# A change to a kernel

A Trainium2 kernel in raw Bass. Each change is traced through the code before it is run; then its result is given, and at the end why.

## The inputs

The reference program's inputs, by name, type and shape:

~~~text
x: float32 [16, 128, 256]
ctx_2048: float32 [16, 128, 256]
mask_Bx1xSxS_fk0: float32 [16, 1, 128, 128]
g_xattn: float32 [2]
g_ffn: float32 [2]
L0_xattn_theta_w: float32 [64, 128]
L0_xattn_theta_b: float32 [64]
L0_xattn_phi_w: float32 [64, 128]
L0_xattn_phi_b: float32 [64]
L0_xattn_g_w: float32 [64, 128]
L0_xattn_g_b: float32 [64]
L0_xattn_ln_gamma: float32 [64, 256]
L0_xattn_ln_beta: float32 [64, 256]
L0_xattn_out_w: float32 [128, 64]
L0_xattn_out_b: float32 [128]
L0_ffn_gate_w: float32 [64, 256]
L0_ffn_w_gate: float32 [64, 256, 176]
L0_ffn_w_up: float32 [64, 256, 176]
L0_ffn_w_down: float32 [64, 176, 256]
L0_ffn_sw_gate: float32 [256, 352]
L0_ffn_sw_up: float32 [256, 352]
L0_ffn_sw_down: float32 [352, 256]
L1_xattn_Wq: float32 [256, 256]
L1_xattn_Wk: float32 [256, 256]
L1_xattn_Wv: float32 [256, 256]
L1_xattn_Wo: float32 [256, 256]
L1_xattn_gate: float32 [1, 32, 1, 1]
L1_ffn_gate_weight: float32 [8, 256]
L1_ffn_w1: float32 [8, 256, 256]
L1_ffn_w2: float32 [8, 256, 256]
~~~

## The kernel

This version passes the check below. Parts that the changes do not touch are left out, as marked.

~~~python
import concourse.bass as bass
from concourse import mybir
from contextlib import ExitStack
import numpy as np
F32 = mybir.dt.float32
BF16 = mybir.dt.bfloat16
U32 = mybir.dt.uint32
I32 = mybir.dt.int32
ACT = mybir.ActivationFunctionType
ALU = mybir.AluOpType
AX = mybir.AxisListType
P = 128
B, S, H = 16, 128, 256
TOK = B * S
HC = H // P
LAT = 64
E1, K1, I1, CAP1 = 64, 6, 176, 32
SLOTS1 = E1 * CAP1
# ... lines 19 to 21 left out
ROW = H + E1
# ... lines 23 to 28 left out
F32_MIN = float(np.finfo(np.float32).min)
SKIP = 1.0e6
W1 = 4
R2 = 4
class Count:
    def __init__(self):
        self.n = 0
    def one(self):
        self.n += 1
        return 1
    def restart(self):
        n, self.n = self.n, 0
        return n
def rsqrt(nc, dve, done, count, y, v, half, t):
# ... lines 43 to 45 left out
    vec.tensor_scalar(y.bitcast(I32), t.bitcast(I32), -1.0, float(RSQRT_MAGIC), ALU.mult, ALU.add).then_inc(done, count.one())
# ... lines 47 to 54 left out
def build(nc, x, ctx, ctxT, mask, gates, theta_w, theta_b, phi_w, phi_b, g_w, g_b, gamma, beta, out_w, out_b,
# ... lines 56 to 60 left out
    with ExitStack() as whole:
        def sb(name, shape, dt=F32, where=whole):
            return where.enter_context(nc.sbuf_tensor(name, shape, dt))
# ... lines 64 to 66 left out
        X = sb("X", [P, B, H])
# ... lines 68 to 71 left out
        iota_e = sb("iota_e", [P, E1])
        idx1f = sb("idx1f", [P, B])
        idx1 = sb("idx1", [P, B], U32)
        rs_t, rs_h = sb("rs_t", [P, W1]), sb("rs_h", [P, W1])
        zrow = sb("zrow", [P, ROW])
        shared = sb("shared", [P, B * 3 * H], BF16)
        parts = shared[:, :].rearrange("p (j k h) -> p j k h", k=3, h=H)
        slot_g = sb("slot_g", [P, B], U32)
        wt2 = sb("wt2", [P, B])
        iota_t = sb("iota_t", [P, P])
        onehot = [sb(f"onehot{p}", [P, SLOTS1 // P, P], BF16) for p in range(2)]
        dve_done, pool_done = sem("dve_done"), sem("pool_done")
        one_ready = sem("one_ready")
        pe_passed, pool_passed = sem("pe_passed"), sem("pool_passed")
        consts_in, zero_made, zero_out = sem("consts_in"), sem("zero_made"), sem("zero_out")
        tanh_made, hgate_made, shared_in = sem("tanh_made"), sem("hgate_made"), sem("shared_in")
        def which_slots(nc, pool, count, p):
            for j in range(SLOTS1 // P):
                nc.gpsimd.tensor_scalar(onehot[p][:, j, :], iota_t[:, :], idx1f[:, j:j + 1], None, ALU.is_equal).then_inc(pool_done, count.one())
            pool.wait_ge(pool_done, count.n)
            nc.gpsimd.tensor_scalar(iota_t[:, :], iota_t[:, :], float(P), None, ALU.add).then_inc(pool_done, count.one())
            pool.wait_ge(pool_done, count.n)
            pool.sem_inc(one_ready, 1)
        phase12 = ExitStack()
        wgu_sb = [sb(f"wgu{r}", [P, 4, HC, 2 * I1], where=phase12) for r in range(R2)]
        wd_sb = [sb(f"wd{r}", [I1H, 4, 2, H], where=phase12) for r in range(R2)]
        experts_in = [sem(f"experts_in{r}") for r in range(R2)]
        down_in = [sem(f"down_in{r}") for r in range(R2)]
# ... lines 100 to 107 stand in the diff
            gam, bet = (sb(n, [LAT, H], where=ph) for n in ("gam", "bet"))
            ow, ob = sb("ow", [LAT, P], where=ph), sb("ob", [P, 1], where=ph)
            mean64 = sb("mean64", [LAT, LAT], where=ph)
# ... lines 111 to 119 stand in the diff
            prT = [sb(f"prT{p}", [P, 2, H], where=ph) for p in range(W1)]
            hh = [sb(f"hh{p}", [LAT, H], where=ph) for p in range(W1)]
            row = sb("row", [P, W1, ROW], where=ph)
            xT = [sb(f"xT{p}", [P, HC, P], where=ph) for p in range(W1)]
            sg = [sb(f"sg{p}", [P, 3, P], where=ph) for p in range(W1)]
            st = sb("st", [P, W1, 6], where=ph)
            mv = sb("mv", [P, W1, 2], where=ph)
            mvv = sb("mvv", [P, W1], where=ph)
            rstd = sb("rstd", [P, W1], where=ph)
            st2 = sb("st2", [LAT, W1, 2], where=ph)
            nmax = sb("nmax", [P, W1, 2], where=ph)
            psm = sb("psm", [P, W1, 2], where=ph)
            rin = sb("rin", [P, W1, 2], where=ph)
            t8 = sb("t8", [P, W1, 8], where=ph)
# ... lines 134 to 140 stand in the diff
            cumc = sb("cumc", [P, W1, E1], BF16, where=ph)
# ... lines 142 to 148 stand in the diff
            bank_a = [pb[2 * p] for p in range(W1)]
            bank_b = [pb[2 * p + 1] for p in range(W1)]
            NIT = B // W1
            with nc.Block() as block:
                @block.sync
                def _(sp):
                    def load_batches(it):
                        sp.dma_start(X[:, bass.ds(it * W1, W1), :], x[:, bass.ds(it * W1, W1), :]).then_inc(s["x_in"], 16)
                        sp.dma_start(CX[:, bass.ds(it * W1, W1), :], ctx[:, bass.ds(it * W1, W1), :]).then_inc(s["x_in"], 16)
                    load_batches(0)
                    for dst, src in ((phw, phi_w), (thw, theta_w), (gw, g_w), (thb, theta_b), (phb, phi_b), (idn, ident),
                                     (gam, gamma), (bet, beta), (ow, out_w), (ob, out_b), (upr, upper)):
                        sp.dma_start(dst[:, :], src).then_inc(consts_in, 16)
                    sp.dma_start(gb[:, :, :], g_b.rearrange("(a c l) -> a c l", a=1, c=1).to_broadcast([P, 2, LAT])).then_inc(consts_in, 16)
                    sp.dma_start(tanh_g[:, :], gates.rearrange("(a n) -> a n", a=1).to_broadcast([P, 4])).then_inc(consts_in, 16)
                    sp.dma_start(g1w[:, :, :], gate1_w).then_inc(shared_in, 16)
                    sp.dma_start(sgu[:, :, :], sw_gu).then_inc(shared_in, 16)
                    sp.dma_start(sdn[:, 0:2, :], sw_d[0:2 * P, :].rearrange("(c p) n -> p c n", p=P)).then_inc(shared_in, 16)
                    sp.dma_start(sdn[0:IS - 2 * P, 2, :], sw_d[2 * P:IS, :]).then_inc(shared_in, 16)
                    def store_rows(it):
                        for p in range(W1):
                            sp.wait_ge(s["row_ready"], it * W1 + p + 1)
                            sp.dma_start(rows1[bass.ds((it * W1 + p) * P, P), :], row[:, p, :]).then_inc(row_out[p], 16)
                    for p in range(W1):
                        sp.sem_inc(row_out[p], 16)
                    for r in range(R2):
                        sp.dma_start(wgu_sb[r][:, :, :, :], w_gu[:, 4 * r:4 * r + 4, :, :]).then_inc(experts_in[r], 16)
                        sp.dma_start(wd_sb[r][:, :, :, :], w_d[:, 4 * r:4 * r + 4, :, :]).then_inc(down_in[r], 16)
                    with sp.Fori(0, NIT - 1) as it:
                        sp.wait_ge(s["x_in"], it * 32 + 32)
                        load_batches(it + 1)
                        store_rows(it)
                    sp.wait_ge(zero_made, 2)
                    sp.dma_start(rows1[TOK:TOK + 1, :], zrow[0:1, :]).then_inc(zero_out, 16)
                    sp.dma_start(youts[SLOTS2:SLOTS2 + 1, :], zrow[0:1, 0:H]).then_inc(zero_out, 16)
                    for c in range(SLOTS2 // P):
                        sp.dma_start(rows2[c * P:(c + 1) * P, :], zrow[:, 0:H]).then_inc(zero_out, 16)
                    store_rows(NIT - 1)
                    sp.wait_ge(zero_out, 16 * (2 + SLOTS2 // P))
                    for p in range(W1):
                        sp.wait_ge(row_out[p], 16 * (NIT + 1))
                @block.gpsimd
                def _(pool):
                    gp, did = nc.gpsimd, Count()
# ... lines 193 to 200 stand in the diff
                    pool.wait_ge(pool_done, did.n)
# ... lines 202 to 207 stand in the diff
                    sc = nc.scalar
                    act.wait_ge(consts_in, CONSTS1)
                    sc.activation(tanh_g[:, :], tanh_g[:, :], ACT.Tanh).then_inc(tanh_made, 1)
                    with act.Fori(0, NIT) as it:
                        for p in range(W1):
                            act.wait_ge(s["pt_ready"], it * W1 + p + 1)
                            sc.activation(th[p][:, 0:H], bank_a[p][0:LAT, 0:H], ACT.Identity, bias=phb[:, 0:1])
                            sc.activation(th[p][:, H:2 * H], bank_a[p][0:LAT, H:2 * H], ACT.Identity, bias=thb[:, 0:1]).then_inc(s["pt_sb"], 1)
                        for p in range(W1):
                            act.wait_ge(s["nm_ready"], it * W1 + p + 1)
                            for c in range(2):
                                last = sc.activation(pr[p][:, c, :], bank_a[p][:, c * H:(c + 1) * H], ACT.Exp,
                                                     bias=nmax[:, p, c:c + 1], accum_out=psm[:, p, c:c + 1])
                            last.then_inc(s["p_ready"], 1)
                        for p in range(W1):
                            act.wait_ge(s["ptr_ready"], it * W1 + p + 1)
                            sc.activation(prT[p][:, :, :], bank_b[p][:, :], ACT.Copy).then_inc(s["prT_sb"], 1)
                        for p in range(W1):
                            act.wait_ge(s["hn_ready"], it * W1 + p + 1)
                            sc.activation(hh[p][:, :], hh[p][:, :], ACT.Relu).then_inc(s["h_ready"], 1)
                        for p in range(W1):
                            act.wait_ge(s["xt_ready"], it * W1 + p + 1)
                            sc.activation(xT[p][:, :, :], bank_a[p][:, 0:H], ACT.Copy).then_inc(s["xT_sb"], 1)
                        for p in range(W1):
                            act.wait_ge(s["lnm_ready"], it * W1 + p + 1)
                            sc.activation(ex[:, p, :], bank_b[p][:, 448:512], ACT.Exp, bias=nmax[:, p, 0:1],
                                          accum_out=psm[:, p, 0:1]).then_inc(s["e_ready"], 1)
                        for p in range(W1):
                            act.wait_ge(s["gu_ready"], it * W1 + p + 1)
                            sc.activation(sg[p][:, 0:2, :], bank_a[p][:, 0:256], ACT.Silu)
                            sc.activation(sg[p][0:96, 2, :], bank_a[p][0:96, 256:384], ACT.Silu).then_inc(s["sg_ready"], 1)
                @block.vector
                def _(dve):
                    v, did = nc.vector, Count()
                    def norm_stats(src, p):
                        v.bn_stats(st[:, p, :], src).then_inc(dve_done, did.one())
                        dve.wait_ge(dve_done, did.n)
                        v.bn_aggr(mv[:, p, :], st[:, p, :]).then_inc(dve_done, did.one())
                        dve.wait_ge(dve_done, did.n)
                        v.tensor_scalar(mvv[:, p:p + 1], mv[:, p, 1:2], EPS, None, ALU.add).then_inc(dve_done, did.one())
                    v.memset(idx1f[:, :], 0.0).then_inc(dve_done, did.one())
                    dve.wait_ge(dve_done, did.n)
                    v.memset(cumc[:, :, :], 2.0 * CAP1).then_inc(dve_done, did.one())
                    dve.wait_ge(dve_done, did.n)
                    v.memset(before[:, 0, :], 0.0).then_inc(dve_done, did.one())
                    dve.wait_ge(dve_done, did.n)
                    for _ in range(W1):
                        dve.sem_inc(s["banks_free"], 1)
                    dve.wait_ge(zero_made, 2)
                    dve.wait_ge(dve_done, did.n)
                    dve.sem_inc(dve_done, -did.restart())
                    def norm_x(it):
                        dve.wait_ge(s["x_in"], it * 32 + 32)
                        for p in range(W1):
                            norm_stats(X[:, bass.ds(it * W1 + p, 1), :], p)
                        dve.wait_ge(dve_done, did.n)
                        rsqrt(nc, dve, dve_done, did, rstd[:, :], mvv[:, :], rs_h[:, :], rs_t[:, :])
# ... lines 265 to 273 stand in the diff
                        v.tensor_tensor(idx1f[:, :], idx1f[:, :], bank_b[p][:, 384:400], ALU.add).then_inc(dve_done, did.one())
                    def step(it, more):
# ... lines 276 to 286 stand in the diff
                            dve.wait_ge(dve_done, did.n)
                            for c in range(2):
                                v.tensor_scalar(pr[p][:, c, :], pr[p][:, c, :], rin[:, p, c:c + 1], None, ALU.mult).then_inc(dve_done, did.one())
                            dve.wait_ge(dve_done, did.n)
                            dve.sem_inc(s["pn_ready"], 1)
                        if more:
                            norm_x(it + 1)
                        for p in range(W1):
                            dve.wait_ge(s["tx_ready"], it * W1 + p + 1)
                            v.bn_stats(st[0:LAT, p, :], bank_a[p][0:LAT, 0:H]).then_inc(dve_done, did.one())
                            dve.wait_ge(dve_done, did.n)
                            v.bn_aggr(st2[:, p, :], st[0:LAT, p, :]).then_inc(dve_done, did.one())
                            dve.wait_ge(dve_done, did.n)
                            v.scalar_tensor_tensor(st2[:, p, 1:2], st2[:, p, 0:1], st2[:, p, 0:1], st2[:, p, 1:2], ALU.mult, ALU.add).then_inc(dve_done, did.one())
                            dve.wait_ge(dve_done, did.n)
                            dve.sem_inc(s["st2_ready"], 1)
                        for p in range(W1):
                            dve.wait_ge(s["mu_ready"], it * W1 + p + 1)
                            v.tensor_copy(mv[0:LAT, p, :], bank_a[p][0:LAT, H:H + 2]).then_inc(dve_done, did.one())
                        dve.wait_ge(dve_done, did.n)
                        v.tensor_tensor(mvv[0:LAT, :], mv[0:LAT, :, 0], mv[0:LAT, :, 0], ALU.mult).then_inc(dve_done, did.one())
                        dve.wait_ge(dve_done, did.n)
                        v.scalar_tensor_tensor(mvv[0:LAT, :], mv[0:LAT, :, 1], EPS, mvv[0:LAT, :], ALU.add, ALU.subtract).then_inc(dve_done, did.one())
                        dve.wait_ge(dve_done, did.n)
                        rsqrt(nc, dve, dve_done, did, rstd[0:LAT, :], mvv[0:LAT, :], rs_h[0:LAT, :], rs_t[0:LAT, :])
                        for p in range(W1):
                            v.scalar_tensor_tensor(hh[p][:, :], bank_a[p][0:LAT, 0:H], mv[0:LAT, p, 0:1], gam[:, :], ALU.subtract, ALU.mult).then_inc(dve_done, did.one())
                            if p:
                                v.scalar_tensor_tensor(hh[p - 1][:, :], hh[p - 1][:, :], rstd[0:LAT, p - 1:p], bet[:, :], ALU.mult, ALU.add).then_inc(s["hn_ready"], 1)
                            dve.wait_ge(dve_done, did.n)
                        v.scalar_tensor_tensor(hh[W1 - 1][:, :], hh[W1 - 1][:, :], rstd[0:LAT, W1 - 1:W1], bet[:, :], ALU.mult, ALU.add).then_inc(s["hn_ready"], 1)
                        for p in range(W1):
                            dve.wait_ge(s["w_ready"], it * W1 + p + 1)
                            xb = X[:, bass.ds(it * W1 + p, 1), :]
                            v.scalar_tensor_tensor(wx[p % 2][:, :], bank_b[p][:, 0:H], ob[:, 0:1], CX[:, bass.ds(it * W1 + p, 1), :].rearrange("p a h -> p (a h)"), ALU.add, ALU.add).then_inc(dve_done, did.one())
                            dve.wait_ge(dve_done, did.n)
                            v.scalar_tensor_tensor(xb.rearrange("p a h -> p (a h)"), wx[p % 2][:, :], tanh_g[:, 0:1], xb.rearrange("p a h -> p (a h)"), ALU.mult, ALU.add).then_inc(dve_done, did.one())
# ... lines 324 to 331 left out
                        for p in range(W1):
                            dve.wait_ge(s["lg_ready"], it * W1 + p + 1)
                            v.tensor_reduce(nmax[:, p, 0:1], bank_b[p][:, 448:512], axis=AX.X, op=ALU.max, negate=True).then_inc(s["lnm_ready"], 1)
                        for p in range(0, W1, 2):
                            two = slice(p, p + 2)
                            dve.wait_ge(s["e_ready"], it * W1 + p + 2)
                            v.reciprocal(rin[:, two, 0], psm[:, two, 0]).then_inc(dve_done, did.one())
                            dve.wait_ge(dve_done, did.n)
                            v.tensor_tensor(ex[:, two, :], ex[:, two, :], rin[:, two, 0:1].to_broadcast([P, 2, E1]), ALU.mult).then_inc(dve_done, did.one())
                            dve.wait_ge(dve_done, did.n)
                            v.max(t8[:, p, :], ex[:, p, :]).then_inc(dve_done, did.one())
                            v.max(t8[:, p + 1, :], ex[:, p + 1, :]).then_inc(dve_done, did.one())
                            dve.wait_ge(dve_done, did.n)
                            v.max_index(i8[:, p, :], t8[:, p, :], ex[:, p, :]).then_inc(dve_done, did.one())
                            v.max_index(i8[:, p + 1, :], t8[:, p + 1, :], ex[:, p + 1, :]).then_inc(dve_done, did.one())
                            dve.wait_ge(dve_done, did.n)
                            v.tensor_copy(i8f[:, two, :], i8[:, two, :]).then_inc(dve_done, did.one())
                            dve.wait_ge(dve_done, did.n)
                            for q in range(2):
                                v.tensor_tensor(eq[:, q, :, :], iota_e[:, :].unsqueeze(1).to_broadcast([P, K1, E1]),
                                                i8f[:, p + q, 0:K1].unsqueeze(2).to_broadcast([P, K1, E1]), ALU.is_equal).then_inc(dve_done, did.one())
                            dve.wait_ge(dve_done, did.n)
                            v.tensor_reduce(mf[:, :, :], eq[:, :, :, :].rearrange("p q k e -> p q e k"), axis=AX.X, op=ALU.add).then_inc(dve_done, did.one())
                            dve.wait_ge(dve_done, did.n)
                            v.tensor_tensor(row[:, two, H:ROW], ex[:, two, :], mf[:, :, :], ALU.mult).then_inc(dve_done, did.one())
                            v.tensor_copy(mb[:, two, :], mf[:, :, :]).then_inc(dve_done, did.one())
                            dve.wait_ge(dve_done, did.n)
                            for q in range(p, p + 2):
                                v.tensor_tensor(before[:, q + 1, :], before[:, q, :], mb[:, q, :], ALU.add).then_inc(dve_done, did.one())
                                dve.wait_ge(dve_done, did.n)
# ... lines 362 to 367 stand in the diff
                            dve.wait_ge(dve_done, did.n)
                            dve.sem_inc(s["hs_ready"], 1)
# ... lines 370 to 375 stand in the diff
                            xb = X[:, bass.ds(it * W1 + p, 1), :].rearrange("p a h -> p (a h)")
                            v.scalar_tensor_tensor(xb, bank_a[p][:, 0:H], tanh_g[:, 2:3], xb, ALU.mult, ALU.add).then_inc(dve_done, did.one())
                            dve.wait_ge(dve_done, did.n)
# ... lines 379 to 384 stand in the diff
                    dve.wait_ge(dve_done, did.n)
                    dve.sem_inc(dve_done, -did.restart())
# ... lines 387 to 394 stand in the diff
                    v.tensor_copy(idx1[:, :], idx1f[:, :]).then_inc(dve_done, did.one())
                    dve.wait_ge(dve_done, did.n)
                    dve.wait_ge(dve_done, did.n)
                    dve.sem_inc(dve_done, -did.restart())
                @block.tensor
                def _(pe):
                    t = nc.tensor
# ... lines 402 to 409 stand in the diff
                    with pe.Fori(0, NIT) as it:
                        for p in range(W1):
                            pe.wait_ge(s["banks_free"], it * W1 + p + 1)
                            pe.wait_ge(s["xn_ready"], it * W1 + p + 1)
                            t.matmul(bank_a[p][0:LAT, 0:H], phw[:, :], xn[p][:, :], start=True, stop=True)
                            t.matmul(bank_a[p][0:LAT, H:2 * H], thw[:, :], CX[:, bass.ds(it * W1 + p, 1), :].rearrange("p a h -> p (a h)"),
                                     start=True, stop=True).then_inc(s["pt_ready"], 1)
                            for c in range(2):
                                last = t.matmul(bank_b[p][:, c * LAT:(c + 1) * LAT], xn[p][:, c * P:(c + 1) * P], gw[:, :], start=True, stop=True)
                            last.then_inc(s["gxp_ready"], 1)
                        for p in range(W1):
                            pe.wait_ge(s["pt_sb"], it * W1 + p + 1)
                            for c in range(2):
# ... lines 423 to 430 stand in the diff
                                for tc in range(2):
                                    last = t.transpose(bank_b[p][:, c * H + tc * P:c * H + (tc + 1) * P], pr[p][:, tc, c * P:(c + 1) * P], idn[:, :])
                            last.then_inc(s["ptr_ready"], 1)
                        for p in range(W1):
                            pe.wait_ge(s["prT_sb"], it * W1 + p + 1)
                            for c in range(2):
                                last = t.matmul(bank_a[p][0:LAT, 0:H], gx[p][:, c, :], prT[p][:, c, :], start=c == 0, stop=c == 1)
                            last.then_inc(s["tx_ready"], 1)
                        for p in range(W1):
                            pe.wait_ge(s["st2_ready"], it * W1 + p + 1)
                            pe.sem_inc(pe_passed, 1)
                            t.matmul(bank_a[p][0:LAT, H:H + 2], mean64[:, :], st2[:, p, :], start=True, stop=True).then_inc(s["mu_ready"], 1)
                        for p in range(W1):
                            pe.wait_ge(s["h_ready"], it * W1 + p + 1)
                            t.matmul(bank_b[p][:, 0:H], ow[:, :], hh[p][:, :], start=True, stop=True).then_inc(s["w_ready"], 1)
                        for p in range(W1):
                            pe.wait_ge(s["xn2_ready"], it * W1 + p + 1)
                            for c in range(HC):
                                last = t.transpose(bank_a[p][:, c * P:(c + 1) * P], row[:, p, c * P:(c + 1) * P], idn[:, :])
                            last.then_inc(s["xt_ready"], 1)
                        pe.wait_ge(shared_in, 16 * 4)
                        for p in range(W1):
                            pe.wait_ge(s["xT_sb"], it * W1 + p + 1)
                            for c in range(HC):
                                last = t.matmul(bank_b[p][:, 448:512], xT[p][:, c, :], g1w[:, c, :], start=c == 0, stop=c == HC - 1)
                            last.then_inc(s["lg_ready"], 1)
                        for k, banks in enumerate((bank_a, bank_b)):
# ... lines 458 to 463 stand in the diff
                                                        start=c == 0, stop=c == HC - 1)
                                if k == 1:
                                    last.then_inc(s["gu_ready"], 1)
                        for p in range(W1):
                            pe.wait_ge(s["hs_ready"], it * W1 + p + 1)
                            pe.wait_ge(s["mb_ready"], it * W1 + p + 1)
                            t.matmul(bank_b[p][:, 448:512], upr[:, :], mb[:, p, :], start=True, stop=False)
                            t.matmul(bank_b[p][:, 448:512], ones_b[:, :], before[:, p, :], start=False, stop=True).then_inc(s["cum_ready"], 1)
                            for j, (o, m) in enumerate(ISC):
# ... lines 473 to 478 stand in the diff
            qrt = sb("qrt", [P, 4], where=ph)
            idxc = [sb(f"idxc{r}", [P, 1], U32, where=ph) for r in range(R2)]
            xs = [sb(f"xs{r}", [P, ROW], where=ph) for r in range(R2)]
            xsT = [sb(f"xsT{q}", [P, HC, P], where=ph) for q in range(2)]
            hm = [sb(f"hm{q}", [P, I1], where=ph) for q in range(2)]
            hT = [sb(f"hT{q}", [I1H, 2, P], where=ph) for q in range(2)]
            w4 = sb("w4", [P, 2, 4], where=ph)
            ws = sb("ws", [P, 2], where=ph)
            yy = [sb(f"yy{q}", [P, H], where=ph) for q in range(2)]
            slots_in = [sem(f"slots_in{r}") for r in range(R2)]
            names = ["slots_free", "st_ready", "xsT_sb", "ug_ready", "silu_ready", "hm_ready", "ht_ready", "hT_sb", "y_ready", "y_taken"]
            s = {n: sem("e_" + n) for n in names}
            NIT = N2 // R2
            def steps(eng, step):
                with eng.Fori(0, NIT - 1) as it:
                    for r in range(R2):
                        step(it, r, True, True)
                for r in range(R2):
                    step(NIT - 1, r, r < R2 - 1, r < R2 - 2)
            with nc.Block() as block:
                @block.sync
                def _(sp):
                    sp.dma_start(qrt[:, :], quarter).then_inc(consts_in, 16)
                    with sp.Fori(1, NIT) as it:
                        for r in range(R2):
                            sp.wait_ge(s["ug_ready"], (it - 1) * R2 + r + 1)
                            sp.dma_start(wgu_sb[r][:, :, :, :], w_gu[:, bass.ds((it * R2 + r) * 4, 4), :, :]).then_inc(experts_in[r], 16)
                            sp.wait_ge(s["y_ready"], (it - 1) * R2 + r + 1)
                            sp.dma_start(wd_sb[r][:, :, :, :], w_d[:, bass.ds((it * R2 + r) * 4, 4), :, :]).then_inc(down_in[r], 16)
                @block.gpsimd
                def _(pool):
                    gp, did = nc.gpsimd, Count()
                    for _ in range(R2):
                        pool.sem_inc(s["slots_free"], 1)
                    with pool.Fori(0, NIT) as it:
                        for r in range(R2):
                            pool.wait_ge(s["slots_free"], it * R2 + r + 1)
                            gp.tensor_copy(idxc[r][:, :], idx1[:, bass.ds(it * R2 + r, 1)]).then_inc(pool_done, did.one())
# ... lines 517 to 520 left out
                        pool.sem_inc(pool_done, -did.restart())
# ... lines 522 to 524 left out
                    pool.sem_inc(pool_done, -did.restart())
# ... lines 526 to 547 left out
                def _(dve):
# ... lines 549 to 562 left out
                    def step(it, r, has1, has2):
# ... lines 564 to 578 left out
                        if r == R2 - 1:
                            dve.wait_ge(dve_done, did.n)
                            dve.sem_inc(dve_done, -did.restart())
                    hidden(0, 0, 16)
                    dve.wait_ge(dve_done, did.n)
                    dve.sem_inc(dve_done, -did.restart())
# ... lines 585 to 630 left out
        with ExitStack() as ph:
# ... lines 632 to 639 left out
            xn = sb("xc", [P, H], where=ph)
# ... lines 641 to 689 left out
            with nc.Block() as block:
                @block.sync
                def _(sp):
# ... lines 693 to 696 left out
                    sp.dma_start(hg[:, :], hgate.rearrange("(a n) -> a n", a=1).to_broadcast([P, NH])).then_inc(consts_in, 16)
# ... lines 698 to 716 left out
                    with sp.Fori(1, B // 2) as it:
# ... lines 718 to 721 left out
                    spread_keys(B - 1, 1)
                @block.gpsimd
                def _(pool):
                    gp, did = nc.gpsimd, Count()
                    for p in range(2):
                        for a in range(2):
                            gp.memset(vv[p][a][:, :, :], 0.0).then_inc(pool_done, did.one())
                    pool.wait_ge(pool_done, did.n)
                    for p in range(2):
                        for a in range(2):
                            gp.memset(vv[p][a][:, :, HD:HD + 1], 1.0).then_inc(pool_done, did.one())
# ... lines 733 to 736 left out
                    def rope(b):
# ... lines 738 to 741 left out
                        gp.tensor_tensor(r4[:, :, 0:hf], q4[:, :, hf:HD], sinv[:, 0:hf].unsqueeze(1).to_broadcast([P, 2 * NH, hf]), ALU.mult).then_inc(pool_done, did.one())
                        gp.tensor_tensor(r4[:, :, hf:HD], q4[:, :, 0:hf], sinv[:, hf:HD].unsqueeze(1).to_broadcast([P, 2 * NH, hf]), ALU.mult).then_inc(pool_done, did.one())
                        pool.wait_ge(pool_done, did.n)
                        gp.tensor_tensor(q4, q4, cosv[:, :].unsqueeze(1).to_broadcast([P, 2 * NH, HD]), ALU.mult).then_inc(pool_done, did.one())
                        pool.wait_ge(pool_done, did.n)
                        gp.tensor_tensor(q4, q4, r4, ALU.add).then_inc(pool_done, did.one())
                        pool.wait_ge(pool_done, did.n)
                        pool.sem_inc(s["rope_ready"], 1)
                    def keys(b, a, spread):
                        if a == 0:
                            pool.wait_ge(s["qkT_sb"], b + 1)
                        else:
                            pool.wait_ge(s["v_sb"], b + 1)
                            pool.sem_inc(pool_passed, 1)
                            for p, n in spread:
                                pool.wait_ge(kd_in[p], n)
                        for c in range(HC):
                            gp.tensor_tensor(kb[a][:, c, :, :], kT[:, a, c, :].unsqueeze(1).to_broadcast([P, 4, P]),
                                             grp[:, :].unsqueeze(2).to_broadcast([P, 4, P]), ALU.mult).then_inc(pool_done, did.one())
                        pool.wait_ge(pool_done, did.n)
                        pool.sem_inc(s["kb_ready"], 1)
                    def scatter(b, p):
                        pool.wait_ge(s["sl_ready"], b + 1)
                        pool.sem_inc(pool_passed, 1)
                        pool.indirect_dma_start(rows2, bass.IndirectOffsetOnAxis(ap=sl[p][:, :], axis=0), xn4[p][:, :], None,
                                                bounds_check=SLOTS2 - 1, oob_is_err=False).then_inc(xn4_out[p], 16)
                    def turn(b, p, has1, has2, end2, scattered, spread):
                        if has2:
                            pool.wait_ge(s["comb_ready"], b + 1)
                            pool.sem_inc(pool_passed, 1)
# ... lines 772 to 788 left out
                    pool.sem_inc(pool_done, -did.restart())
                    with pool.Fori(*LOOP) as b:
# ... lines 791 to 793 left out
                        pool.sem_inc(pool_done, -did.restart())
# ... lines 795 to 797 left out
                    pool.sem_inc(pool_done, -did.restart())
                @block.scalar
                def _(act):
# ... lines 801 to 804 left out
                    def hook(k, b, p, has1, end1, end2):
# ... lines 806 to 827 left out
                        if has1 and k == 10:
                            act.wait_ge(s["qkT_ready"], b + 2)
                            sc.activation(qT[1 - p][:, :, :], mb_[:, 0:H], ACT.Copy, scale=float(HD) ** -0.5)
# ... lines 831 to 862 left out
                    with act.Fori(*LOOP) as b:
# ... lines 864 to 867 left out
                    outputs(B - 1, 15)
# ... lines 869 to 872 left out
                def _(dve):
# ... lines 874 to 881 left out
                    def normalise(i, a, done, count, dst, src):
# ... lines 883 to 892 left out
                        if i == 4:
                            v.tensor_scalar(y.bitcast(I32), t.bitcast(I32), -1.0, float(RSQRT_MAGIC), ALU.mult, ALU.add).then_inc(done, count.one())
# ... lines 895 to 902 left out
                    def combined(b, slot):
# ... lines 904 to 908 left out
                        if 5 <= slot < 18:
                            normalise(slot - 5, 0, s["norm_done"], norm, xn[:, :], batch(b))
                        if slot == 17:
                            normalise(13, 0, s["norm_done"], norm, xn[:, :], batch(b))
                            normalise(14, 0, s["norm_done"], norm, xn[:, :], batch(b))
# ... lines 914 to 918 left out
                    def attended(b, slot):
# ... lines 920 to 922 left out
                        if slot == 19:
                            dve.wait_ge(s["att_done"], att.n)
                            v.tensor_tensor(rr[:, 1, :], rr[:, 1, :], hg[:, :], ALU.mult).then_inc(s["att_done"], att.one())
                            v.tensor_tensor(at[:, :, :], oa[:, 0, :, 0:HD], rr[:, 0, :].unsqueeze(2).to_broadcast([P, NH, HD]), ALU.mult).then_inc(s["att_done"], att.one())
                        if slot == 22:
                            dve.wait_ge(s["att_done"], att.n)
                            v.tensor_tensor(at2[:, :, :], oa[:, 1, :, 0:HD], rr[:, 1, :].unsqueeze(2).to_broadcast([P, NH, HD]), ALU.mult).then_inc(s["att_done"], att.one())
# ... lines 930 to 942 left out
                    def routed(b, p, slot):
# ... lines 944 to 984 left out
                        if slot == 24:
                            dve.wait_ge(s["end_done"], end.n)
                            v.tensor_scalar(sm[:, 6:7], sm[:, 5:6], float(CAP2), None, ALU.is_le).then_inc(s["end_done"], end.one())
                            v.scalar_tensor_tensor(sm[:, 8:9], sm[:, 2:3], float(CAP2), sm[:, 5:6], ALU.mult, ALU.add).then_inc(s["end_done"], end.one())
# ... lines 989 to 995 left out
                        if slot == 28:
                            dve.wait_ge(s["end_done"], end.n)
                            v.tensor_copy(sl[p][:, :], sm[:, 8:9]).then_inc(s["end_done"], end.one())
                            v.tensor_scalar(slot_g[:, bass.ds(b, 1)], sm[:, 8:9], float(SLOTS2), None, ALU.min).then_inc(s["end_done"], end.one())
# ... lines 1000 to 1019 left out
                    def turn(b, p, loads, has1, end1, end2, first=False):
                        dve.wait_ge(dve_done, did.n)
                        for u in range(U):
                            dve.wait_ge(s["sc_ready"], b * U + u + 1)
                            sp4 = score[u % 4][:, :].rearrange("p (h t) -> p h t", h=4)
                            if u < NM:
                                v.tensor_tensor(sp4, sp4, mk[p][:, :].unsqueeze(1).to_broadcast([P, 4, P]), ALU.add).then_inc(dve_done, did.one())
# ... lines 1027 to 1046 left out
                    def restart():
                        for done, count in ((dve_done, did), (s["norm_done"], norm), (s["end_done"], end), (s["att_done"], att)):
                            dve.wait_ge(done, count.n)
                            dve.sem_inc(done, -count.restart())
# ... lines 1051 to 1058 left out
                    restart()
                    with dve.Fori(*LOOP) as b:
                        turn(b, 0, b * 16 + 32, True, True, True)
                        turn(b + 1, 1, b * 16 + 64, True, True, True)
                        restart()
                    for b, has1, has2, end1, end2 in LASTS:
                        turn(b, b % 2, 32 * ((b + 1) // 2 + 1), has1, end1, end2)
                    for w in (14, 15):
                        evacuate(B - 1, w)
                    outputs(B - 1, 8)
                    outputs(B - 1, 12)
# ... lines 1070 to 1072 left out
                    restart()
                @block.tensor
                def _(pe):
# ... lines 1076 to 1084 left out
                    def hook(k, b, p, loads, has1, has2, end1, end2):
# ... lines 1086 to 1099 left out
                        if k == 6 and (has1 or end2):
# ... lines 1101 to 1104 left out
                            if has1:
                                pe.wait_ge(s["xc_ready"], b + 2)
                                for c in range(HC):
                                    last = t.transpose(mb_[:, c * P:(c + 1) * P], xn[:, c * P:(c + 1) * P], idn[:, :])
# ... lines 1109 to 1216 left out
                    with pe.Fori(*LOOP) as b:
# ... lines 1218 to 1221 left out
                    for w in (14, 15):
                        transposes(B - 1, w)
                        values(B - 1, 1, w - 1)
                    values(B - 1, 1, 15)
                    outputs(B - 1, 8)
                    outputs(B - 1, 12)
# ... lines 1228 to 1231 left out
        with ExitStack() as ph:
# ... lines 1233 to 1238 left out
            wt2g = sb("wt2g", [P, B], where=ph)
# ... lines 1240 to 1245 left out
            with nc.Block() as block:
                @block.sync
                def _(sp):
                    with sp.Fori(0, E2 // 2 - 1) as it:
# ... lines 1250 to 1256 left out
                def _(act):
# ... lines 1258 to 1260 left out
                    with act.Fori(0, E2 // 2) as it:
# ... lines 1262 to 1270 left out
                    with act.Fori(0, B // 2) as it:
                        act.wait_ge(s["res_ready"], it * 2 + 2)
                        act.dma_start(out[:, bass.ds(it * 2, 2), :], X[:, bass.ds(it * 2, 2), :]).then_inc(res_out, 16)
                    act.wait_ge(res_out, 16 * (B // 2))
                @block.gpsimd
                def _(pool):
                    gp, did = nc.gpsimd, Count()
# ... lines 1278 to 1282 left out
                    with pool.Fori(0, E2 // 2 - 1) as it:
                        for q in range(2):
                            pool.wait_ge(s["xt_ready"], it * 2 + q + 1)
                            pool.sem_inc(pool_passed, 1)
# ... lines 1287 to 1289 left out
                    with pool.Fori(0, B // NY) as it:
                        for q in range(NY):
                            pool.wait_ge(s["yg_free"], it * NY + q + 1)
                            gp.tensor_copy(sgc[q][:, :], slot_g[:, bass.ds(it * NY + q, 1)]).then_inc(pool_done, did.one())
# ... lines 1294 to 1297 left out
                        pool.sem_inc(pool_done, -did.restart())
                @block.vector
                def _(dve):
# ... lines 1301 to 1317 left out
                    with dve.Fori(0, E2 // 2 - 1) as it:
# ... lines 1319 to 1324 left out
                    dve.sem_inc(dve_done, -did.restart())
                    with dve.Fori(0, B // NY) as it:
# ... lines 1327 to 1333 left out
                def _(pe):
# ... lines 1335 to 1360 left out
                    with pe.Fori(0, E2 // 2 - 1) as it:
# ... lines 1362 to 1370 left out
def kernel(**a):
# ... lines 1372 to 1384 left out
    ins = {
        "x": g["x"].transpose(1, 0, 2), "ctx": g["ctx_2048"].transpose(1, 0, 2),
        "ctxT": g["ctx_2048"].transpose(0, 2, 1).reshape(B, HC, P, S).transpose(0, 2, 1, 3),
# ... lines 1388 to 1394 left out
        "gate1_w": g["L0_ffn_gate_w"].T.reshape(HC, P, E1).transpose(1, 0, 2),
        "w_gu": wgu.reshape(E1, HC, P, 2 * I1).transpose(2, 0, 1, 3),
        "w_d": g["L0_ffn_w_down"].reshape(E1, 2, I1H, H).transpose(2, 0, 1, 3),
# ... lines 1398 to 1415 left out
    args.append(nc.dram_tensor("out_x", (P, B, H), _mb.dt.float32, kind="ExternalOutput").ap())
# ... lines 1417 to 1419 left out
~~~

## The check

Each version is built for the chip and then run in the instruction-level simulator with its race detector on. The run must end, and the outputs must be finite and agree with the reference within bounds. A version can fail by a data race, a semaphore race, a deadlock, NaN or inf, wrong values, a read of memory that it has not written, or a refusal by the build. The simulator fills memory that was never written with NaN and refuses most reads of bytes that still belong to an earlier tile. The race detector takes semaphore waits and drains, with what follows from them, as order. Queue order serves between TensorE's matmuls and transposes, except in the row-tile case below; on another engine it does not order a compute instruction's write after an earlier compute instruction's read, whatever the distance. It also counts as data races, when nothing orders them, two engines on one PSUM bank and 32-partition quadrant, reads included; two matmuls from different row tiles of one tiling mode into one bank and quadrant; and two Pool instructions in which different Q7 cores both read or both write the same 16 partitions, the cores being counted from each operand's start partition. A wait on an engine's compute instruction covers its earlier compute instructions. Most reads of SBUF or PSUM bytes last written under another tensor's name are refused, padding included.

## Change 1, to the kernel above

~~~diff
--- before.py
+++ after.py
@@ -100,8 +100,8 @@
         CONSTS1 = 16 * 13
         with ExitStack() as ph:
             CX = shared[:, 0:2 * B * H].bitcast(F32).rearrange("p (b h) -> p b h", h=H)
-            G = [shared[:, (2 * B + 8 * i) * H:(2 * B + 8 * i + 8) * H].rearrange("p (e c) -> p e c", c=CAP1) for i in range(2)]
-            G += [sb(f"G{i}", [P, E1, CAP1], BF16, where=ph) for i in range(2, W1)]
+            G = sb("G", [P, W1, E1, CAP1], BF16, where=ph)
+            ON_POOL, LAST_ON_POOL = 24, 4
             thw, phw, gw = (sb(n, [P, LAT], where=ph) for n in ("thw", "phw", "gw"))
             thb, phb = (sb(n, [LAT, 1], where=ph) for n in ("thb", "phb"))
             gb = sb("gb", [P, 2, LAT], where=ph)
@@ -111,9 +111,8 @@
             g1w = sb("g1w", [P, HC, E1], where=ph)
             sgu = sb("sgu", [P, HC, 2 * IS], where=ph)
             sdn = sb("sdn", [P, 3, H], where=ph)
-            iota_c = sb("iota_c", [P, CAP1], BF16, where=ph)
-            xn = [sb(f"xn{p}", [P, H], where=ph) for p in range(W1)]
-            wx = [sb(f"wx{p}", [P, H], where=ph) for p in range(2)]
+            xn = [shared[:, 2 * (B + p) * H:2 * (B + p + 1) * H].bitcast(F32) for p in range(W1)]
+            wx = [shared[:, 2 * (B + W1 + p) * H:2 * (B + W1 + p + 1) * H].bitcast(F32) for p in range(2)]
             th = [sb(f"th{p}", [LAT, 2 * H], where=ph) for p in range(W1)]
             gx = [sb(f"gx{p}", [P, 2, LAT], where=ph) for p in range(W1)]
             pr = [sb(f"pr{p}", [P, 2, H], where=ph) for p in range(W1)]
@@ -134,7 +133,7 @@
             i8 = sb("i8", [P, W1, 8], U32, where=ph)
             i8f = sb("i8f", [P, W1, 8], where=ph)
             ex = sb("ex", [P, W1, E1], where=ph)
-            eq = sb("eq", [P, 2, K1, E1], where=ph)
+            eq = sb("eq", [P, 2, K1, E1], BF16, where=ph)
             mf = sb("mf", [P, 2, E1], where=ph)
             mb = sb("mb", [P, W1, E1], BF16, where=ph)
             before = sb("before", [P, W1 + 1, E1], BF16, where=ph)
@@ -142,7 +141,7 @@
             names = ["x_in", "xn_ready", "pt_ready", "gxp_ready", "pt_sb", "gx_sb", "sc_ready", "nm_ready",
                      "p_ready", "pn_ready", "ptr_ready", "prT_sb", "tx_ready", "st2_ready", "mu_ready",
                      "hn_ready", "h_ready", "w_ready", "xn2_ready", "xt_ready", "xT_sb", "lg_ready", "gu_ready",
-                     "lnm_ready", "e_ready", "mb_ready", "cum_ready", "G_ready", "ix_ready", "sg_ready",
+                     "lnm_ready", "e_ready", "mb_ready", "cum_ready", "cumc_ready", "G_pool", "G_dve", "ix_ready", "sg_ready",
                      "hs_ready", "dn_ready", "banks_free", "row_ready"]
             s = {n: sem(n) for n in names}
             row_out = [sem(f"row_out{p}") for p in range(W1)]
@@ -193,8 +192,6 @@
                     gp.memset(zrow[:, :], 0.0).then_inc(zero_made, 1)
                     gp.iota(iota_e[:, :], [[1, E1]], base=0, channel_multiplier=0, allow_small_or_imprecise_dtypes=True).then_inc(pool_done, did.one())
                     pool.wait_ge(pool_done, did.n)
-                    gp.iota(iota_c[:, :], [[1, CAP1]], base=0, channel_multiplier=0, allow_small_or_imprecise_dtypes=True).then_inc(pool_done, did.one())
-                    pool.wait_ge(pool_done, did.n)
                     gp.iota(iota_t[:, :], [[1, P]], base=0, channel_multiplier=0, allow_small_or_imprecise_dtypes=True).then_inc(pool_done, did.one())
                     pool.wait_ge(pool_done, did.n)
                     gp.memset(mean64[:, :], 1.0 / LAT).then_inc(pool_done, did.one())
@@ -202,6 +199,16 @@
                     gp.memset(ones_b[:, :], 1.0).then_inc(pool_done, did.one())
                     pool.wait_ge(pool_done, did.n)
                     pool.sem_inc(zero_made, 1)
+                    pool.sem_inc(pool_done, -did.restart())
+                    def compare(it, n):
+                        pool.wait_ge(s["cumc_ready"], it + 1)
+                        pool.sem_inc(pool_passed, 1)
+                        for c in range(n):
+                            last = gp.tensor_scalar(G[:, :, :, c], cumc[:, :, :], float(c), None, ALU.is_le)
+                        last.then_inc(s["G_pool"], 1)
+                    with pool.Fori(0, NIT) as it:
+                        compare(it, ON_POOL)
+                    compare(NIT, LAST_ON_POOL)
                     pool.sem_inc(pool_done, -did.restart())
                 @block.scalar
                 def _(act):
@@ -265,9 +272,10 @@
                         for p in range(W1):
                             v.tensor_scalar(xn[p][:, :], X[:, bass.ds(it * W1 + p, 1), :], mv[:, p, 0:1], rstd[:, p:p + 1],
                                             ALU.subtract, ALU.mult).then_inc(s["xn_ready"], 1)
-                    def slots_of(it, p):
-                        v.tensor_tensor(G[p][:, :, :], cumc[:, p, :].unsqueeze(2).to_broadcast([P, E1, CAP1]),
-                                        iota_c[:, :].unsqueeze(1).to_broadcast([P, E1, CAP1]), ALU.is_le).then_inc(s["G_ready"], 1)
+                    def compare(n):
+                        for c in range(n, CAP1):
+                            last = v.tensor_scalar(G[:, :, :, c], cumc[:, :, :], float(c), None, ALU.is_le)
+                        last.then_inc(s["G_dve"], 1)
                     def add_slots(it, p):
                         dve.wait_ge(s["ix_ready"], it * W1 + p + 1)
                         dve.wait_ge(dve_done, did.n)
@@ -276,11 +284,10 @@
                         for p in range(W1):
                             dve.wait_ge(s["gxp_ready"], it * W1 + p + 1)
                             v.tensor_tensor(gx[p][:, :, :], bank_b[p][:, 0:2 * LAT].rearrange("p (c l) -> p c l", c=2), gb[:, :, :], ALU.add).then_inc(s["gx_sb"], 1)
-                            slots_of(it, p)
+                        compare(ON_POOL)
                         for p in range(W1):
                             dve.wait_ge(s["sc_ready"], it * W1 + p + 1)
                             v.tensor_reduce(nmax[:, p, :], bank_a[p][:, :].rearrange("p (c t) -> p c t", c=2), axis=AX.X, op=ALU.max, negate=True).then_inc(s["nm_ready"], 1)
-                            add_slots(it, p)
                         for p in range(W1):
                             dve.wait_ge(s["p_ready"], it * W1 + p + 1)
                             v.reciprocal(rin[:, p, :], psm[:, p, :]).then_inc(dve_done, did.one())
@@ -362,6 +369,7 @@
                             dve.sem_inc(s["mb_ready"], 2)
                             dve.sem_inc(s["row_ready"], 2)
                         for p in range(W1):
+                            add_slots(it, p)
                             dve.wait_ge(s["sg_ready"], it * W1 + p + 1)
                             v.tensor_tensor(sg[p][:, 0:2, :], sg[p][:, 0:2, :], bank_b[p][:, 0:256].rearrange("p (c t) -> p c t", c=2), ALU.mult).then_inc(dve_done, did.one())
                             v.tensor_tensor(sg[p][0:96, 2, :], sg[p][0:96, 2, :], bank_b[p][0:96, 256:384], ALU.mult).then_inc(dve_done, did.one())
@@ -370,6 +378,8 @@
                         for p in range(W1):
                             dve.wait_ge(s["cum_ready"], it * W1 + p + 1)
                             v.tensor_scalar(cumc[:, p, :], bank_b[p][:, 448:512], 2.0 * CAP1, None, ALU.min).then_inc(dve_done, did.one())
+                        dve.wait_ge(dve_done, did.n)
+                        dve.sem_inc(s["cumc_ready"], 1)
                         v.tensor_copy(before[:, 0, :], before[:, W1, :]).then_inc(dve_done, did.one())
                         for p in range(W1):
                             dve.wait_ge(s["dn_ready"], it * W1 + p + 1)
@@ -379,6 +389,7 @@
                             dve.sem_inc(s["banks_free"], 1)
                         dve.wait_ge(dve_done, did.n)
                         dve.sem_inc(dve_done, -did.restart())
+                    dve.sem_inc(s["cumc_ready"], 1)
                     norm_x(0)
                     dve.wait_ge(tanh_made, 1)
                     dve.wait_ge(consts_in, CONSTS1)
@@ -387,8 +398,7 @@
                     with dve.Fori(0, NIT - 1) as it:
                         step(it, True)
                     step(NIT - 1, False)
-                    for p in range(W1):
-                        slots_of(NIT, p)
+                    compare(LAST_ON_POOL)
                     for p in range(W1):
                         add_slots(NIT, p)
                     dve.wait_ge(dve_done, did.n)
@@ -402,8 +412,9 @@
                     pe.wait_ge(consts_in, CONSTS1)
                     pe.wait_ge(zero_made, 2)
                     def slots(it, p):
-                        pe.wait_ge(s["G_ready"], it * W1 + p + 1)
-                        gf = G[p][:, :, :].rearrange("p e c -> p (e c)")
+                        pe.wait_ge(s["G_pool"], it + 1)
+                        pe.wait_ge(s["G_dve"], it + 1)
+                        gf = G[:, p, :, :].rearrange("p e c -> p (e c)")
                         for j in range(SLOTS1 // P):
                             last = t.matmul(bank_b[p][:, 384 + j:385 + j], gf[:, j * P:(j + 1) * P], ones_b[:, 0:1], start=True, stop=True)
                         last.then_inc(s["ix_ready"], 1)
@@ -423,8 +434,6 @@
                                 last = t.matmul(bank_a[p][:, c * H:(c + 1) * H], th[p][:, H + c * P:H + (c + 1) * P], th[p][:, 0:H], start=True, stop=True)
                             last.then_inc(s["sc_ready"], 1)
                         for p in range(W1):
-                            slots(it, p)
-                        for p in range(W1):
                             pe.wait_ge(s["gx_sb"], it * W1 + p + 1)
                             pe.wait_ge(s["pn_ready"], it * W1 + p + 1)
                             for c in range(2):
@@ -458,6 +467,7 @@
                             for p in range(W1):
                                 if k == 1:
                                     pe.wait_ge(s["e_ready"], it * W1 + p + 1)
+                                    slots(it, p)
                                 for j, (o, m) in enumerate(ISC):
                                     for c in range(HC):
                                         last = t.matmul(banks[p][0:m, j * P:(j + 1) * P], sgu[:, c, k * IS + o:k * IS + o + m], xT[p][:, c, :],
@@ -473,6 +483,7 @@
                                 last = t.matmul(bank_a[p][:, 0:H], sg[p][0:m, j, :], sdn[0:m, j, :], start=j == 0, stop=j == 2)
                             last.then_inc(s["dn_ready"], 1)
                     for p in range(W1):
+                        pe.wait_ge(s["cumc_ready"], NIT + 1)
                         slots(NIT, p)
         N2 = SLOTS1 // P
         with ExitStack() as ph:
~~~

### Trace

1. Hunks in order.
- Setup: list `G` (two parts inside `shared`, two own tensors) becomes one tensor `G` [P, 4, 64, 32] BF16. `ON_POOL, LAST_ON_POOL = 24, 4` appear.
- `iota_c` is removed. `xn[0..3]` and `wx[0..1]` become FP32 views of `shared`.
- `eq` becomes BF16.
- Semaphore `G_ready` goes; `cumc_ready`, `G_pool`, `G_dve` come.
- Pool: `iota_c` iota and wait removed; an extra restart, `compare(it, n)`, a `Fori` of 4 trips and a tail are added.
- DVE: `slots_of` becomes `compare(n)`. `add_slots(it, p)` moves from the score loop to just before the `sg_ready` wait. `cumc_ready` is incremented once before the loop and once per step. The tail uses `compare(LAST_ON_POOL)`.
- PE: `slots` waits on `G_pool` and `G_dve`. Its call moves from after the scores into the `k == 1` part of the gate/up loop, writing `bank_b[p]` columns 384 to 399. The tail waits `cumc_ready >= NIT + 1`.

2. Does the new layout of `shared` overlap? It has 16*3*256 = 12288 BF16 elements. `CX` takes 0 to 8192. `xn[p]` starts at 8192 + 512p, so the four end at 10240. `wx` takes 10240 to 11264. Nothing overlaps, and each view is 512 BF16, hence 256 FP32, at a start that is a multiple of 4 bytes. `xn` is written by the `tensor_scalar` of `norm_x` and `wx` by its `scalar_tensor_tensor` before any read, under the name `shared`. Growth of space: G adds 8192 bytes, while `xn` gives back 4096, `wx` 2048, `eq` 1536 and `iota_c` 64. The net is +448 bytes, too small to sum further.

3. Are the new compares legal and complete? `G[:, :, :, c]` is [P, 4, 64], the shape of `cumc`. Pool writes c = 0..23 and DVE c = 24..31; in the tail Pool writes 0..3 and DVE 4..31. Together they cover 32 columns in both cases, with disjoint bytes. Both operands are in SBUF, so the Trainium skill's ban on GpSimd in PSUM is not touched. All Pool operands start at partition 0, so each Q7 core keeps to its own 16 partitions.

4. Is `cumc` ordered? First trip: DVE memsets `cumc`, waits, and later runs `dve.sem_inc(s["cumc_ready"], 1)`; Pool waits for 1. At it = 1, Pool waits for 2, given by step 0 after `dve.wait_ge(dve_done, did.n)`. At it = 3 it waits for 4, given by step 2. The tail waits for 5 = NIT + 1, given by step 3. For overwriting, DVE writes `cumc` in step it only after `add_slots(it, p)` waited on `ix_ready`. PE signals that after waiting `G_pool >= it + 1` and `G_dve >= it + 1`. So Pool's reads and DVE's own reads are both finished through semaphores.

5. Is `G` overwritten while PE reads it? Pool's next compare waits for `cumc_ready`, which follows all four `ix_ready` waits of that step. DVE's next compare also stands after them on a queue that waited. The tail's move of columns 4..23 from Pool to DVE is covered by the same chain: PE waited on `G_pool` = 4 before raising `ix_ready` to 16. No race on `G`.

6. Deadlock? In step 0, PE reaches `slots(0, 0)` after `e_ready` 1. `G_pool` needs `cumc_ready` 1 and `G_dve` comes at the head of the DVE step. Both exist before DVE waits for `ix_ready`. DVE reaches `add_slots(0, 0)` after `e_ready` 4, and ACT produces those without any DVE step beyond `lnm_ready`. No cycle appears. Pool's last `pool.sem_inc(pool_done, -did.restart())` adds zero, since `compare` does not count in `did`. How the builder treats a zero increment is not shown; as arithmetic it changes nothing.

7. The moved PE call, with its neighbours. On PE for k = 1, p = 0: `pe.wait_ge(s["e_ready"], it * W1 + p + 1)`, then `slots(it, p)`, which writes 16 single columns in `bank_b[0]` and ends with `last.then_inc(s["ix_ready"], 1)`. Right after it come the up matmuls, `t.matmul(banks[p][0:m, j * P:(j + 1) * P], ...)`, into the same `bank_b[0]`, columns 0..383. For j = 0 the Silu and multiply shapes show all 128 partitions in use. Only after these does `gu_ready` rise.

8. Does the DVE read wait for those matmuls? `add_slots` waits `dve.wait_ge(s["ix_ready"], it * W1 + p + 1)` and `dve_done`, then runs `v.tensor_tensor(idx1f[:, :], idx1f[:, :], bank_b[p][:, 384:400], ALU.add)`. With it = 0, p = 0 it needs `ix_ready` >= 1, which the last slot matmul meets before the up matmuls of bank 0 run. The chain that covers the up matmuls is `gu_ready`, ACT's Silu, then `sg_ready`. The DVE waits for it one line later: `add_slots(it, p)` precedes `dve.wait_ge(s["sg_ready"], it * W1 + p + 1)`.

9. Could an earlier DVE wait cover them by another road? Before `add_slots(0, 0)` the DVE has waited for `lg_ready` 4 and `e_ready` 4. `lg_ready` is raised by PE before the gate/up loop. `e_ready` comes from ACT's Exp, which waits only for `lnm_ready`, and ACT's `gu_ready` waits come after all four Exps. None follows an up matmul. `ix_ready` 1 covers only PE instructions up to the slot matmul. Nor do the up matmuls wait for the DVE read: `mb_ready` and `hs_ready` are waited for only in the next PE loop.

10. Does a neighbouring p save it? For p = 1, DVE has waited for `sg_ready` 1, so `gu_ready` 1, which covers bank 0 only. `ix_ready` 2 precedes bank 1's up matmuls, so the same gap stands for p = 1, 2 and 3, and a middle step repeats it: at it = 2, p = 1, the waits are 10 and 9. In the old place the next PE write of `bank_b[p]` waited for `pn_ready`, which DVE raised after its `add_slots`. That cover went with the move.

11. Do disjoint columns excuse it? The Trainium skill's PSUM page says that two engines on one bank and 32-partition quadrant collide even when the columns are disjoint, a TensorE write against a VectorE read included. Columns 384..399 and 0..383 are in the same 2 KiB bank, all four quadrants are touched by both, so this is a bank conflict.

12. Remaining places. `slots` in the tail follows the last `dn_ready`; its bank 0 to 3 contents are read with no later PE matmul into those banks in this block, and each p has its own bank. `eq` in BF16 holds only 0 and 1 and `mf` stays FP32, so sums up to 6 are exact. Slot columns use `start=True, stop=True` before the up groups start in that bank, and the logits at 448..511 were already read by ACT (`e_ready`), so no open accumulation is cut.

13. Weighing. `cumc`, `G`, the `shared` views and the counts close. What remains is the unordered pair in `bank_b[p]`: PE's up matmuls after `ix_ready` against DVE's read in `add_slots`, first met in trip 0 at p = 0. The values would not be damaged by address, so the forecast is a race report for the PSUM bank, with order missing whatever the timing.

Verdict before the run: it fails with a data race (chance of passing: 5 in 100).

### Result

The version failed with a data race.

~~~text
PsumBankConflict: PSUM bank conflict (core 0): DVE READ(bank1) and the earlier PE WRITE(bank1) both use PSUM bank 1, partitions 0-31, and nothing orders them: the earlier instruction is PE instruction #118 and engine DVE is only synchronized with PE instructions through #112.
Prior Instruction I-1443 :  PE Matmult out=[dt.float32@bank1_set+256:[[512, 96], [1, 128]]] in=[dt.float32@xT0_set+128:[[256, 128], [1, 128]], dt.float32@sgu_set+1312:[[1408, 128], [1, 96]]] start_tensor_calc=False stop_tensor_calc=True tile_size=(128, 128) tile_position=(0, 0)  update:S[gu_ready]++1
Current Instruction I-802 : DVE TensorTensor wait:S[dve_done]>=127 out=[dt.float32@idx1f_set:[[16, 128], [1, 16]]] in=[dt.float32@idx1f_set:[[16, 128], [1, 16]], dt.float32@bank1_set+384:[[512, 128], [1, 16]]] op=AluOpType.add  update:S[dve_done]++1
~~~

## Trying a fix

Step 8 found it: instruction I-802 is `add_slots` reading `bank_b[0]`, bank 1, after `ix_ready` through PE #112; I-1443, PE #118, is its last up matmul and raises `gu_ready`. The read needs the `sg_ready` wait before it, for every `p`.

~~~diff
--- before.py
+++ after.py
@@ -370,6 +370,6 @@
                             dve.sem_inc(s["row_ready"], 2)
                         for p in range(W1):
+                            dve.wait_ge(s["sg_ready"], it * W1 + p + 1)
                             add_slots(it, p)
-                            dve.wait_ge(s["sg_ready"], it * W1 + p + 1)
                             v.tensor_tensor(sg[p][:, 0:2, :], sg[p][:, 0:2, :], bank_b[p][:, 0:256].rearrange("p (c t) -> p c t", c=2), ALU.mult).then_inc(dve_done, did.one())
                             v.tensor_tensor(sg[p][0:96, 2, :], sg[p][0:96, 2, :], bank_b[p][0:96, 256:384], ALU.mult).then_inc(dve_done, did.one())
~~~

The `sg_ready` wait follows ACT's wait on `gu_ready`, so all up matmuls in `bank_b[p]` end before the read. PE's next write there, the `upr` matmul, waits for `hs_ready`, raised after a `dve_done` wait that covers the read. ACT needs nothing from `add_slots`, so no cycle arises; counts and space stay the same. A second fault hidden behind the first, for instance in the tail or in left-out lines, is the remaining risk. Chance of passing: 88 in 100.

The patched version stopped with an error in the simulator.

~~~text
AssertionError: I-241 :  PL EventSemaphore  update:S[pool_done]+=0 changes semaphore pool_done (id: 101) by zero: no wait can observe that update
~~~

### A second try, on top of the first

The run reports no bank conflict any more and stops on another error, which the first fault had hidden. The message names a Pool update of `pool_done` by zero. Change 1 added `pool.sem_inc(pool_done, -did.restart())` after `pool.sem_inc(zero_made, 1)`; `restart` returns the count and sets it to 0. `compare` never calls `did.one()`, so the older restart, after `compare(NIT, LAST_ON_POOL)`, adds minus 0. Step 6 saw that zero and left its treatment open. One restart has to go. Taking out the added one leaves the older line to subtract the whole setup count, still after `pool.wait_ge(pool_done, did.n)`. The printed DVE restarts of this block follow counted instructions, so none of them adds zero.

~~~diff
--- before.py
+++ after.py
@@ -200,5 +200,4 @@
                     pool.wait_ge(pool_done, did.n)
                     pool.sem_inc(zero_made, 1)
-                    pool.sem_inc(pool_done, -did.restart())
                     def compare(it, n):
                         pool.wait_ge(s["cumc_ready"], it + 1)
~~~

The remaining Pool restart subtracts the setup's counted instructions, a nonzero number, and leaves `pool_done` at zero for the next block, where a new `Count` starts. Nothing inside `compare` waits on `pool_done`, so the value standing through the loop harms no wait. The decrement follows the setup's own wait on the same engine. The order supplied by the first patch is untouched. What stays open is a further fault later in the run, in the tail or in left-out lines. Chance of passing: 86 in 100.

The patched version passed the check.

The last run bears out both patches together: no bank conflict and no zero update remain in the simulator, and the patched version was not run on a chip. The first patch cures the bank conflict. The second leaves no update by zero, which would have changed no semaphore value, so it only meets the simulator's rule. Change 1 otherwise stays. The second hunk was not run without the first.

"One restart has to go" is too strong: counting a `compare` instruction on `pool_done` could also make the update nonzero. So is "The read needs the `sg_ready` wait before it": a wait on `gu_ready` would also put the up matmuls before the read.

## Why change 1 failed

Two engines on one PSUM bank and 32-partition quadrant need an order even at disjoint columns; the check states this, and so does the Trainium skill's PSUM page. Before the change, PE's next write to `bank_b[p]` waited for `pn_ready`.

For the second fault the rule is the simulator's: a semaphore update by zero is refused, because no wait can observe it. Before the change, this block's one Pool restart subtracted the setup's count.

A chip is exposed to the first fault: the PSUM page reports `PSUM_COLLISION` and mostly wrong data for colliding reads, so `idx1f` could be corrupted when the accesses coincide.

The trace in hindsight. The forecast of a data race was right, and steps 7 to 11 decided it.

Step 6 found the zero increment but let it go as arithmetic that changes nothing. The build accepted it; the simulator refused it once the bank conflict was gone. Step 13 is therefore wrong that only the unordered pair in `bank_b[p]` remained: the zero update was a second fault. The patched version keeps the `cumc`, `G` and `shared` changes and passed.

To carry over. When a matmul group and its reader move into a phase that also writes the same PSUM bank, check that the other matmuls into that bank and quadrant are ordered against the read too: the reader's wait covers them, or they wait for the read. When a counter restart is added, check that every later restart still has something to subtract.
